# A change to a kernel

A Trainium2 kernel in raw Bass for eight cores. Each change is traced through the code before it is run; then its result is given, and at the end why.

## The inputs

From the reference program:

~~~python
kernel_name = 'mk_seq_postln_d1_jaxref_1024_7b060e'
def setup_inputs(seed: int = 0):
    np.random.seed(seed)
    _w = jnp.asarray
    def _L0_attn_setup():
        import jax, jax.numpy as jnp
        import numpy as np
        import math
        B, S, E, H = (2, 2048, 1024, 16)
        D = E // H
        WINDOW = 512
        EPS = 1e-05
        def _layernorm(x, gamma, beta):
            mu = jnp.mean(x, axis=-1, keepdims=True)
            var = jnp.var(x, axis=-1, keepdims=True)
            return (x - mu) * jax.lax.rsqrt(var + EPS) * gamma + beta
        key = jax.random.key(seed)
        ks = jax.random.split(key, 5)
        return {'x': jax.random.normal(ks[0], (B, S, E), jnp.float32), 'W_qkv': jax.random.normal(ks[1], (E, 3 * E), jnp.float32) * E ** (-0.5), 'b_qkv': jax.random.normal(ks[2], (3 * E,), jnp.float32) * 0.02, 'q_gamma': jnp.ones((D,), jnp.float32), 'q_beta': jnp.zeros((D,), jnp.float32), 'k_gamma': jnp.ones((D,), jnp.float32), 'k_beta': jnp.zeros((D,), jnp.float32), 'W_out': jax.random.normal(ks[3], (E, E), jnp.float32) * E ** (-0.5), 'b_out': jax.random.normal(ks[4], (E,), jnp.float32) * 0.02}
    _L0_attn_in = _L0_attn_setup()
    def _L0_ffn_setup():
        import jax, jax.numpy as jnp
        import numpy as np
        EPS_RMS = 1e-06
        EPS_ACT = 1e-05
        def simple_rms_norm(x):
            ms = jnp.mean(jnp.square(x), axis=-1, keepdims=True)
            return x * jax.lax.rsqrt(ms + EPS_RMS)
        def activation_quant(x):
            absmax = jnp.max(jnp.abs(jax.lax.stop_gradient(x)), axis=-1, keepdims=True)
            scale = 127.0 / jnp.clip(absmax, EPS_ACT, None)
            q = jnp.clip(jnp.round(x * scale), -128.0, 127.0) / scale
            return x + jax.lax.stop_gradient(q - x)
        key = jax.random.key(seed)
        k1, k2, k3 = jax.random.split(key, 3)
        B, S, D_IN, D_OUT = (8, 8192, 1024, 1024)
        x = jax.random.normal(k1, (B, S, D_IN), dtype=jnp.float32)
        w_int8 = jax.random.randint(k2, (D_OUT, D_IN), -128, 128, dtype=jnp.int32)
        weight_scale = jnp.float32(127.0 / 0.06)
        bias = jax.random.normal(k3, (D_OUT,), dtype=jnp.float32) * 0.01
        return {'x': x, 'w_int8': w_int8, 'weight_scale': weight_scale, 'bias': bias}
    _L0_ffn_in = _L0_ffn_setup()
    _d = {
        "L0_attn_x": _L0_attn_in["x"],
        "L0_attn_W_qkv": _L0_attn_in["W_qkv"],
        "L0_attn_b_qkv": _L0_attn_in["b_qkv"],
        "L0_attn_q_gamma": _L0_attn_in["q_gamma"],
        "L0_attn_q_beta": _L0_attn_in["q_beta"],
        "L0_attn_k_gamma": _L0_attn_in["k_gamma"],
        "L0_attn_k_beta": _L0_attn_in["k_beta"],
        "L0_attn_W_out": _L0_attn_in["W_out"],
        "L0_attn_b_out": _L0_attn_in["b_out"],
        "L0_ffn_w_int8": _L0_ffn_in["w_int8"],
        "L0_ffn_weight_scale": _L0_ffn_in["weight_scale"],
        "L0_ffn_bias": _L0_ffn_in["bias"],
    }
    _x0 = _d["L0_attn_x"]
    _d["L0_attn_x"] = jax.random.normal(jax.random.fold_in(jax.random.key(seed), 1), (8, 2048, 1024), dtype=_x0.dtype)
    del _x0
    return _d
~~~

## The kernel

This version passes the check below. Parts that the changes do not touch are left out, as marked.

~~~python
import numpy as np
import ml_dtypes
import contextlib
import math
import concourse.bass as bass
import concourse.mybir as mybir
from concourse.bass_utils import run_bass_kernel_spmd
F32 = mybir.dt.float32
BF16 = mybir.dt.bfloat16
I32 = mybir.dt.int32
AF = mybir.ActivationFunctionType
ALU = mybir.AluOpType
AX = mybir.AxisListType
BF16NP = ml_dtypes.bfloat16
S = 2048
E = 1024
H = 16
D = 64
NT = S // 128
NG = NT // 4
NP = NG * 8
ALPHA = 0.5
MAGIC = 12582912.0
DEN = 2.0 ** -60
NKEY = 63
FIRST, LAST = -4, 42
U_R4 = ([(4, 0, 0, 4)], "diag0")
U_R3 = ([(3, 0, 0, 4)], "far3")
U_R20 = ([(2, 0, 0, 3), (0, 384, 0, 1)], "far23")
U_R57 = ([(5, 0, 1, 3), (7, 384, 3, 1)], "diag03")
U_R16 = ([(1, 0, 0, 2), (6, 256, 2, 2)], "far1diag2")
U_R6 = ([(6, 256, 2, 2)], "diag2")
def units(g):
    return [U_R4, U_R57, U_R6] if g == 0 else [U_R4, U_R3, U_R20, U_R57, U_R16]
def base(p):
    return 3 * p if p < 8 else 24 + 5 * (p - 8)
def pv_units(s, j):
    out = []
    if 0 <= s < NP:
        out += [(s, i) for i in {3: [0, 1], 4: [2]}.get(j, [])]
    if 8 <= s - 1 < NP:
        out += [(s - 1, i) for i in {0: [3], 1: [4]}.get(j, [])]
    return out
def proj_tile(s):
    g, c = s // 8 - 1, s % 8
    return 4 * g + c - 1 if 1 <= c <= 4 and 0 <= g < NG else None
def ffn_tile(s):
    t = proj_tile(s - 4)
    return t
def chunk(s):
    return s + 4 if 0 <= s + 4 < NP else None
def v_unit(s):
    v = s + 4
    return (v // 8, v % 4, v % 8 // 4) if 0 <= v < NP else None
def build_nc():
    nc = bass.Bass("TRN2", target_bir_lowering=False)
    def dram(n, shape, dt_=F32):
        return nc.dram_tensor(n, shape, dt_, kind="ExternalInput").ap()
    d_x = dram("x", [S, E])
    d_xT = dram("xT", [NG, 128, 8, 512])
    d_wqk = dram("wqk", [8, 128, 8, 256])
    d_wv = dram("wv", [128, 8, E])
    d_wo = dram("wo", [128, 8, E])
    d_w8 = dram("w8", [128, 8, E], I32)
    d_cv = dram("cv", [128, 32])
    d_bo = dram("bo", [128, E])
    d_fb = dram("fb", [128, E])
    d_cb = dram("cb", [128, 896], BF16)
    d_pc = dram("pc", [128, 128])
    d_out = nc.dram_tensor("out", [S, E], F32, kind="ExternalOutput").ap()
    st = contextlib.ExitStack()
    with st:
        def sb(n, s, dt_):
            return st.enter_context(nc.sbuf_tensor(n, s, dt_)).ap()
        def ps(n, s, dt_):
            return st.enter_context(nc.psum_tensor(n, s, dt_)).ap()
        def sem(n):
            return st.enter_context(nc.semaphore(n))
        wqk = sb("wqk_s", [128, 8 * 8 * 256], BF16).rearrange("p (c k n) -> p c k n", k=8, n=256)
        wv = sb("wv_s", [128, 8 * E], BF16).rearrange("p (k n) -> p k n", n=E)
        wo = sb("wo_s", [128, 8 * E], BF16).rearrange("p (k n) -> p k n", n=E)
        wf = sb("wf_s", [128, 8 * E], BF16).rearrange("p (k n) -> p k n", n=E)
        xT = [sb("xT%d" % i, [128, 8 * 512], BF16).rearrange("p (k n) -> p k n", n=512)
              for i in range(2)]
# ... lines 85 to 89 left out
        xh_all = sb("xh", [128, 4 * E], F32)
        xh = [xh_all[:, i * E:(i + 1) * E] for i in range(4)]
        wst = [xh_all[:, i * 2048:(i + 1) * 2048] for i in range(2)]
# ... lines 93 to 103 left out
        bo = sb("bo_s", [128, E], BF16)
        fb = sb("fb_s", [128, E], BF16)
# ... lines 106 to 111 left out
        wmean = [sb("wmean%d" % i, [128, 32], F32) for i in range(2)]
        gmax = sb("gmax", [128, 8], F32)
        stats = [sb("stats%d" % i, [128, 32], F32) for i in range(4)]
        gq8, bq8, kap, eps5, eps6, lden = [hv[:, i:i + 1] for i in range(6)]
# ... lines 116 to 119 left out
        ov = [ps("ov%d" % i, [128, 512], F32) for i in range(2)]
        d0 = ps("d0", [128, 512], F32)
        d1 = ps("d1", [128, 512], F32)
        d1b = d1.bitcast(BF16)
        s_const = sem("const_in")
        s_wst = [sem("wst_in%d" % i) for i in range(2)]
        s_xT = [sem("xT_in%d" % i) for i in range(2)]
        s_wv, s_wo, s_w8, s_rep = sem("wv_in"), sem("wo_in"), sem("w8_in"), sem("rep_in")
        s_xh = [sem("xh_in%d" % i) for i in range(4)]
        s_o = [sem("out_done%d" % i) for i in range(4)]
        s_bmm = sem("bias_mm")
        s_z = sem("z_done")
        s_var = sem("var_done")
        s_gd = sem("guard_done")
        s_C = sem("shift_done")
        s_V = sem("v_done")
        s_S = sem("scores_done")
        s_pv = sem("pv_done")
        s_proj = sem("proj_done")
        s_q8T = sem("q8T_done")
        s_ffn = sem("ffn_done")
        s_dv = sem("dve_step")
        s_pre = sem("dve_prepared")
        s_cen = sem("w_centred")
        s_nq = sem("zq_read")
        s_nk = sem("zk_read")
        s_q8s = sem("q8s_ready")
        s_kp = sem("keys_ready")
        s_cr = sem("crep_ready")
        s_qp = sem("queries_ready")
        s_vev = sem("v_ready")
        s_at = sem("attn_ready")
        s_h = sem("h_ready")
        s_mv = sem("h_stats")
        s_mr = sem("h_shift")
        s_ms = sem("x1_ms")
# ... lines 156 to 166 left out
        s_rec = sem("rec_ready")
        s_r1 = sem("h_rstd")
        s_x1 = sem("x1_ready")
        s_r2 = sem("x1_rms")
        s_r3 = sem("y_rstd")
        s_pl = sem("pool_prepared")
        s_sq = sem("sq_ready")
        s_pm = sem("masked")
        s_bd = sem("bd_ready")
        s_xb = sem("xh_bias")
        s_xf = sem("x1_bias")
        def half(ap, h):
            return ap[:, h * 512:(h + 1) * 512]
        def both(ap, c0, c1):
            return ap.rearrange("p (h n) -> p h n", n=512)[:, :, c0:c1]
        def sync_program(e):
            e.dma_start(out=cv, in_=d_cv).then_inc(s_const, 16)
            e.dma_start(out=cb, in_=d_cb).then_inc(s_const, 16)
            e.dma_start(out=pc, in_=d_pc).then_inc(s_const, 16)
            for c in range(8):
                if c >= 2:
                    e.wait_ge(s_cen, c - 1)
                e.dma_start(out=wst[c % 2].rearrange("p (k n) -> p k n", n=256), in_=d_wqk[c]
                            ).then_inc(s_wst[c % 2], 16)
            for t in range(NT):
                if t < 4:
                    e.wait_ge(s_cen, 8)
                else:
                    e.wait_ge(s_out, t - 3)
                    e.dma_start(out=d_out[(t - 4) * 128:(t - 3) * 128, :], in_=xh[t % 4]
                                ).then_inc(s_o[t % 4], 16)
                    e.wait_ge(s_o[t % 4], 16 * (t // 4))
                e.dma_start(out=xh[t % 4], in_=d_x[t * 128:(t + 1) * 128, :]
                            ).then_inc(s_xh[t % 4], 16)
            for t in range(NT - 4, NT):
                e.wait_ge(s_out, t + 1)
                e.dma_start(out=d_out[t * 128:(t + 1) * 128, :], in_=xh[t % 4]
                            ).then_inc(s_o[t % 4], 16)
            for i in range(4):
                e.wait_ge(s_o[i], 16 * (NT // 4))
        def tensor_program(e):
            free = {}
            def take(bank):
                if bank in free:
                    e.wait_ge(*free[bank])
            def z(n, i):
                g, c = n // 8, n % 8
                take("d0")
                if i == 0:
                    e.wait_ge(s_xT[g % 2], 16 * (g // 2 + 1))
                    if g == 0:
                        e.wait_ge(s_cen, c + 1)
                for k in range(8):
                    m = e.matmul(d0, wqk[:, c, k, i * 128:(i + 1) * 128], xT[g % 2][:, k, :],
                                 start=(k == 0), stop=(k == 7))
                m.then_inc(s_z, 1)
                free["d0"] = (s_zb, 2 * n + i + 1)
            def var(n, i):
                take("d1")
                e.wait_ge(s_sq, 2 * n + i + 1)
                e.matmul(d1, blk, sq[i], start=True, stop=True).then_inc(s_var, 1)
                free["d1"] = (s_lnv, 2 * n + i + 1)
            def guard(n):
                take("d1")
                e.wait_ge(s_q8s, n + 1)
                e.wait_ge(s_bd, n + 1)
                for i in range(4):
                    m = e.matmul(d1[:, i * 128:(i + 1) * 128], q8s[:, i * 128:(i + 1) * 128],
                                 bd[:, i * 128:(i + 1) * 128], start=True, stop=True)
                m.then_inc(s_gd, 1)
                free["d1"] = (s_cr, n + 1)
            def shift(n):
                take("d1")
                for i in range(4):
                    m = e.matmul(d1[:, i * 128:(i + 1) * 128], crep[:, i * 128:(i + 1) * 128],
                                 id32, start=True, stop=True)
                m.then_inc(s_C, 1)
                free["d1"] = (s_qp, n + 1)
            def v(s):
                g, i, hf = v_unit(s)
                take("d0")
                if s == FIRST:
                    e.wait_ge(s_wv, 16)
                for k in range(8):
                    m = e.matmul(d0, xT[g % 2][:, k, i * 128:(i + 1) * 128], half(wv[:, k], hf),
                                 start=(k == 0), stop=(k == 7))
                m.then_inc(s_V, 1)
                free["d0"] = (s_vev, s + 5)
            def proj(t, hf):
                g, i = t // 4, t % 4
                take("d0")
                e.wait_ge(s_at, 8 * g + 8)
                for k in range(8):
                    m = e.matmul(d0, qa[g % 2][:, k, i * 128:(i + 1) * 128], half(wo[:, k], hf),
                                 start=(k == 0), stop=(k == 7))
                m.then_inc(s_proj, 1)
                free["d0"] = (s_h, 2 * t + hf + 1)
            def ffn(t, hf):
                take("d0")
                e.wait_ge(s_q8e, t + 1)
                if t == 0:
                    e.wait_ge(s_w8, 16)
                for k in range(8):
                    m = e.matmul(d0, q8T[t % 2][:, k * 128:(k + 1) * 128], half(wf[:, k], hf),
                                 start=(k == 0), stop=(k == 7))
                m.then_inc(s_ffn, 1)
                free["d0"] = (s_y, 2 * t + hf + 1)
            def q8_transposes(t):
                take("d1")
                e.wait_ge(s_q8, t + 1)
                for k in range(8):
                    m = e.transpose(d1b[:, k * 128:(k + 1) * 128],
                                    q8[t % 2][:, k * 128:(k + 1) * 128], ident)
                m.then_inc(s_q8T, 1)
                free["d1"] = (s_q8e, t + 1)
            def scores(p, u):
                g, c = p // 8, p % 8
                k = base(p) + u
                if u == 0:
                    e.wait_ge(s_qp, p + 1)
                if k >= 2:
                    e.wait_ge(s_exp, k - 1)
                for r, col, q0, nq in units(g)[u][0]:
                    slot = (4 * g - 4 + r) % 8
                    for h in range(2):
                        m = e.matmul(sc[k % 2][:, h * 512 + col:h * 512 + col + nq * 128],
                                     kT[64 * h:64 * h + 64, c, slot * 128:(slot + 1) * 128],
                                     qa[g % 2][64 * h:64 * h + 64, c, q0 * 128:(q0 + nq) * 128],
                                     start=True, stop=True)
                m.then_inc(s_S, 1)
            def pv(p, u):
                g, c = p // 8, p % 8
                k = base(p) + u
                if u == 0:
                    if p:
                        e.wait_ge(s_at, p)
                    e.wait_ge(s_vev, 8 * g + 4 * (c // 4) + 4)
                e.wait_ge(s_pm, k + 1)
                pieces = units(g)[u][0]
                last_u = len(units(g)) - 1
                for i, (r, col, q0, nq) in enumerate(pieces):
                    slot = (4 * g - 4 + r) % 8
                    for h in range(2):
                        m = e.matmul(ov[h][:, q0 * 128:(q0 + nq) * 128],
                                     vt[:, slot, c, 64 * h:64 * h + 128],
                                     pT[k % 4][:, h * 512 + col:h * 512 + col + nq * 128],
                                     start=(u == 0), stop=(u == last_u and i == len(pieces) - 1))
                m.then_inc(s_pv, 1)
            e.wait_ge(s_const, 48)
            e.matmul(d0[:, 0:16], pc, cv[:, 8:24], start=True, stop=True).then_inc(s_bmm, 1)
            free["d0"] = (s_pre, 2)
            for s in range(FIRST, LAST):
                n, vs = chunk(s), v_unit(s)
                tp, tf = proj_tile(s), ffn_tile(s)
                tq = proj_tile(s - 3)
                for j in range(5):
                    if 0 <= s < NP and j < len(units(s // 8)):
                        scores(s, j)
                    if n is not None and j < 2:
                        z(n, j)
                    if vs is not None and j == 2:
                        v(s)
                    if j >= 3 and tp is not None:
                        proj(tp, j - 3)
                    if j >= 3 and tf is not None:
                        ffn(tf, j - 3)
                    for p, u in pv_units(s, j):
                        pv(p, u)
                    if j == 0 and tq is not None:
                        q8_transposes(tq)
                    if n is not None and 1 <= j <= 2:
                        var(n, j - 1)
                    if j == 3 and chunk(s - 1) is not None:
                        guard(n - 1 if n is not None else NP - 1)
                    if j == 4 and chunk(s - 1) is not None:
                        e.wait_ge(s_cr, chunk(s - 1) + 1)
                        shift(chunk(s - 1))
                    if s == 4 and j >= 3:
                        take("d0")
                        e.wait_ge(s_wo, 16)
                        for k in range(8):
                            m = e.matmul(d0, bvr[:, k, :], half(wo[:, k], j - 3),
# ... lines 349 to 351 left out
        def vector_program(e):
            step = [0]
            def mark(i):
                step[0] += 1
                i.then_inc(s_dv, 1)
            def centre(c):
                w = wst[c % 2].rearrange("p (s u) -> p s u", u=64)
                wm = wmean[c % 2]
                e.wait_ge(s_wst[c % 2], 16 * (c // 2 + 1))
                mark(e.tensor_reduce(out=wm, in_=w, axis=AX.X, op=ALU.add))
                e.wait_ge(s_dv, step[0])
                mark(e.tensor_single_scalar(out=wm, in_=wm, scalar=1.0 / 64, op=ALU.mult))
                e.wait_ge(s_dv, step[0])
                e.tensor_tensor(
                    out=wqk[:, c].rearrange("p k (s u) -> p (k s) u", u=64), in0=w,
                    in1=wm.rearrange("p (s u) -> p s u", u=1).broadcast_to([128, 32, 64]),
                    op=ALU.subtract).then_inc(s_cen, 1)
            def scale_q(n):
                e.wait_ge(s_rstd, n + 1)
                e.tensor_mul(nrm, zb[0], half(lnv, 0)).then_inc(s_nq, 1)
            def queries(n):
                g, c = n // 8, n % 8
                e.wait_ge(s_nq, n + 1)
                if n:
                    e.wait_ge(s_gd, n)
                e.tensor_scalar(out=q8s, in0=nrm, scalar1=gq8, scalar2=bq8,
                                op0=ALU.mult, op1=ALU.add).then_inc(s_q8s, 1)
                e.wait_ge(s_q8s, n + 1)
                if g >= 2:
# ... lines 381 to 383 left out
            def keys(n):
                g, c = n // 8, n % 8
                e.wait_ge(s_q8s, n + 1)
                e.tensor_mul(nrm, zb[1], half(lnv, 1)).then_inc(s_nk, 1)
                e.wait_ge(s_nk, n + 1)
                if n >= 16:
                    e.wait_ge(s_S, base(n - 7))
                slot = (4 * g) % 8
                e.tensor_scalar(out=kT[:, c, slot * 128:(slot + 4) * 128], in0=nrm,
                                scalar1=ALPHA, scalar2=None, op0=ALU.add).then_inc(s_kp, 1)
            def guard_max(n):
                dv = d1.rearrange("p (s u) -> p s u", u=64)
                e.wait_ge(s_gd, n + 1)
                if n < 8:
                    mark(e.tensor_reduce(out=gmax[:, 0:2], in_=dv[:, 0:2, 0:1], axis=AX.X,
                                         op=ALU.max, negate=True))
                    mark(e.tensor_reduce(out=gmax[:, 2:8], in_=dv[:, 2:8, 0:NKEY], axis=AX.X,
                                         op=ALU.max, negate=True))
                else:
                    mark(e.tensor_reduce(out=gmax, in_=dv[:, :, 0:NKEY], axis=AX.X, op=ALU.max,
                                         negate=True))
                e.wait_ge(s_dv, step[0])
                if n:
                    e.wait_ge(s_C, n)
                else:
                    e.wait_ge(s_pre, 2)
                e.tensor_tensor(
                    out=crep.rearrange("p (s u) -> p s u", u=64),
                    in0=dv[:, :, 63:64].broadcast_to([128, 8, 64]),
                    in1=gmax.rearrange("p (s u) -> p s u", u=1).broadcast_to([128, 8, 64]),
                    op=ALU.add).then_inc(s_cr, 1)
            def shift_queries(n):
                q = qa[n // 8 % 2][:, n % 8, :]
                e.wait_ge(s_C, n + 1)
                e.tensor_add(q, d1, q).then_inc(s_qp, 1)
            def v_evict(s):
                g, i, hf = v_unit(s)
                e.wait_ge(s_V, s + 5)
                dst = vt[:, (4 * g + i) % 8, 4 * hf:4 * hf + 4, :].rearrange(
                    "p c (s u) -> p c s u", u=64)
                e.tensor_copy(out=dst[:, :, 0:3:2, :],
                              in_=d0.rearrange("p (c s u) -> p c s u", s=2, u=64)
                              ).then_inc(s_vev, 1)
            def attn_out(p):
                g, c = p // 8, p % 8
                e.wait_ge(s_rec, p + 1)
                for h in range(2):
                    r = slice(64 * h, 64 * h + 64)
                    m = e.tensor_mul(qa[g % 2][r, c, :], ov[h][r, :], rec[r, :])
                    if h == 0:
                        mark(m)
                    else:
                        m.then_inc(s_at, 1)
            def h_evict(t, hf):
                L = stats[t % 4]
                e.wait_ge(s_proj, 2 * t + hf + 1)
                if hf == 0:
                    e.wait_ge(s_xb, t + 1)
                h = half(xh[t % 4], hf)
                e.tensor_add(h, d0, h).then_inc(s_h, 1)
                e.wait_ge(s_h, 2 * t + hf + 1)
                mark(e.bn_stats(out=L[:, 6 * hf:6 * hf + 6], in_=h))
                if hf == 1:
                    e.wait_ge(s_dv, step[0])
                    e.bn_aggr(out=L[:, 12:14], in_=L[:, 0:12]).then_inc(s_mv, 1)
            def first_norm(t):
                L, x1 = stats[t % 4], xh[t % 4]
                e.wait_ge(s_r1, t + 1)
                e.tensor_scalar(out=L[:, 23:24], in0=L[:, 12:13], scalar1=L[:, 14:15],
                                scalar2=-1.0, op0=ALU.mult, op1=ALU.mult).then_inc(s_mr, 1)
                e.tensor_scalar(out=L[:, 15:16], in0=L[:, 13:14], scalar1=L[:, 14:15],
                                scalar2=L[:, 14:15], op0=ALU.mult, op1=ALU.mult
                                ).then_inc(s_ms, 1)
                e.wait_ge(s_x1, t + 1)
                mark(e.tensor_reduce(out=L[:, 17:18], in_=x1, axis=AX.X, op=ALU.max,
                                     apply_absolute_value=True))
            def quant_scales(t):
                L = stats[t % 4]
                e.wait_ge(s_r2, t + 1)
                e.wait_ge(s_dv, step[0])
                mark(e.tensor_scalar(out=L[:, 18:19], in0=L[:, 17:18], scalar1=L[:, 16:17],
                                     scalar2=1e-5, op0=ALU.mult, op1=ALU.max))
                e.wait_ge(s_dv, step[0])
                mark(e.reciprocal(out=L[:, 19:20], in_=L[:, 18:19]))
                mark(e.tensor_scalar(out=L[:, 21:22], in0=L[:, 18:19], scalar1=wsr,
                                     scalar2=1.0 / 127, op0=ALU.mult, op1=ALU.mult))
                e.wait_ge(s_dv, step[0] - 1)
                mark(e.tensor_scalar(out=L[:, 20:21], in0=L[:, 19:20], scalar1=L[:, 16:17],
                                     scalar2=127.0, op0=ALU.mult, op1=ALU.mult))
            def quantise(t):
                L, x1 = stats[t % 4], xh[t % 4]
                e.wait_ge(s_dv, step[0])
                if t:
                    e.wait_ge(s_q8, t)
                if t >= 2:
                    e.wait_ge(s_q8T, t - 1)
                for hf in range(2):
                    e.wait_ge(s_dv, step[0])
                    mark(e.tensor_scalar(out=qtmp, in0=half(x1, hf), scalar1=L[:, 20:21],
                                         scalar2=MAGIC, op0=ALU.mult, op1=ALU.add))
                    e.wait_ge(s_dv, step[0])
                    m = e.tensor_scalar(out=half(q8[t % 2], hf), in0=qtmp, scalar1=MAGIC,
                                        scalar2=None, op0=ALU.subtract)
                    if hf == 0:
                        mark(m)
                    else:
                        m.then_inc(s_q8, 1)
            def q8T_evict(t):
                e.wait_ge(s_q8T, t + 1)
                if t >= 2:
                    e.wait_ge(s_ffn, 2 * (t - 1))
                e.tensor_copy(out=q8T[t % 2], in_=d1b).then_inc(s_q8e, 1)
            def y_evict(t, hf):
                L = stats[t % 4]
# ... lines 498 to 501 left out
                e.scalar_tensor_tensor(out=y, in0=d0, scalar=L[:, 21:22], in1=y,
                                       op0=ALU.mult, op1=ALU.add).then_inc(s_y, 1)
                e.wait_ge(s_y, 2 * t + hf + 1)
                mark(e.bn_stats(out=L[:, 6 * hf:6 * hf + 6], in_=y))
                if hf == 1:
                    e.wait_ge(s_dv, step[0])
                    e.bn_aggr(out=L[:, 12:14], in_=L[:, 0:12]).then_inc(s_mv2, 1)
            def second_norm(t):
                L, y = stats[t % 4], xh[t % 4]
                e.wait_ge(s_r3, t + 1)
                e.tensor_scalar(out=y, in0=y, scalar1=L[:, 12:13], scalar2=L[:, 14:15],
                                op0=ALU.subtract, op1=ALU.mult).then_inc(s_out, 1)
            mark(e.memset(eps5, 1e-5))
            mark(e.memset(eps6, 1e-6))
# ... lines 516 to 519 left out
            mark(e.scalar_tensor_tensor(out=kap, in0=gk, scalar=-ALPHA, in1=cv[:, 3:4],
                                        op0=ALU.mult, op1=ALU.add))
            e.wait_ge(s_dv, step[0])
            mark(e.tensor_scalar(out=hv[:, 6:8], in0=cv[:, 5:7], scalar1=gk, scalar2=None,
                                 op0=ALU.mult))
            e.tensor_scalar(out=hv[:, 8:10], in0=cv[:, 5:7], scalar1=kap, scalar2=None,
                            op0=ALU.mult).then_inc(s_pre, 1)
            e.wait_ge(s_bmm, 1)
            e.tensor_copy(out=bqk, in_=d0[:, 0:16]).then_inc(s_pre, 1)
            centre(0)
            centre(1)
            for s in range(FIRST, LAST):
                n = chunk(s)
                m1, m2 = chunk(s - 1), chunk(s - 2)
                tp, tf = proj_tile(s), ffn_tile(s)
                tb, tq, to = proj_tile(s - 1), proj_tile(s - 3), ffn_tile(s - 1)
                if m1 is not None:
                    scale_q(m1)
                if m2 is not None:
                    shift_queries(m2)
                if m1 is not None:
                    queries(m1)
                    keys(m1)
                if tq is not None:
                    q8T_evict(tq)
                if s + 6 < 8:
                    centre(s + 6)
                if tb is not None:
                    first_norm(tb)
                if to is not None:
                    second_norm(to)
                if v_unit(s) is not None:
                    v_evict(s)
                if 0 <= s - 1 < NP:
                    attn_out(s - 1)
                if tb is not None:
                    quant_scales(tb)
                for hf in range(2):
                    if tp is not None:
                        h_evict(tp, hf)
                    if tf is not None:
                        y_evict(tf, hf)
                    if s == 4:
                        if hf == 0:
                            e.wait_ge(s_rep, 32)
                        e.wait_ge(s_bmm, 2 + hf)
                        e.tensor_add(half(bo, hf), d0, half(bo, hf)).then_inc(s_bo, 1)
                    if hf == 0 and m1 is not None:
                        guard_max(m1)
                if tb is not None:
                    quantise(tb)
                if s == -1:
                    e.tensor_copy(out=bvr, in_=cv[:, 24:32].rearrange("p (k u) -> p k u", u=1)
                                  .broadcast_to([128, 8, 128])).then_inc(s_pre, 1)
        def scalar_program(e):
            step = [0]
            def mark(i):
                step[0] += 1
                i.then_inc(s_ac, 1)
            def z_evict(n, i):
                e.wait_ge(s_z, 2 * n + i + 1)
                if n:
                    e.wait_ge(s_nk if i else s_nq, n)
                else:
                    e.wait_ge(s_pre, 2)
                col = 8 * i + n % 8
                e.activation(out=zb[i], in_=d0, func=AF.Identity, bias=bqk[:, col:col + 1]
                             ).then_inc(s_zb, 1)
            def ln_var(n, i):
                e.wait_ge(s_var, 2 * n + i + 1)
                e.activation(out=half(lnv, i), in_=d1, func=AF.Ln, bias=eps5).then_inc(s_lnv, 1)
            def exp_unit(p, u):
                k = base(p) + u
                e.wait_ge(s_S, k + 1)
                if k >= 4:
                    e.wait_ge(s_pv, k - 3)
                if units(p // 8)[u] is U_R6:
                    e.activation(out=both(pT[k % 4], 256, 512), in_=both(sc[k % 2], 256, 512),
                                 func=AF.Exp).then_inc(s_exp, 1)
                else:
                    e.activation(out=pT[k % 4], in_=sc[k % 2], func=AF.Exp).then_inc(s_exp, 1)
            def denominators(p):
                e.wait_ge(s_pv, base(p + 1))
                if p:
                    e.wait_ge(s_at, p)
                mark(e.activation(out=rec[0:64, :], in_=ov[0][64:128, :], func=AF.Ln,
                                  scale=DEN))
                mark(e.activation(out=rec[64:128, :], in_=ov[1][0:64, :], func=AF.Ln,
                                  scale=DEN))
                e.wait_ge(s_ac, step[0])
                e.activation(out=rec, in_=rec, func=AF.Exp, bias=lden, scale=-1.0).then_inc(s_rec, 1)
            def rstd(L, c_in, c_out, eps, ready):
                mark(e.activation(out=L[:, 22:23], in_=L[:, c_in:c_in + 1], func=AF.Ln, bias=eps))
                e.wait_ge(s_ac, step[0])
                e.activation(out=L[:, c_out:c_out + 1], in_=L[:, 22:23], func=AF.Exp, scale=-0.5
                             ).then_inc(ready, 1)
            def first_norm(t):
                L, x1 = stats[t % 4], xh[t % 4]
                e.wait_ge(s_mr, t + 1)
                e.activation(out=x1, in_=x1, func=AF.Identity, bias=L[:, 23:24],
                             scale=L[:, 14:15]).then_inc(s_x1, 1)
            for s in range(FIRST, LAST):
                n = chunk(s)
                tb, to = proj_tile(s - 1), ffn_tile(s - 1)
                if 0 <= s < NP:
                    exp_unit(s, 0)
                if tb is not None:
                    e.wait_ge(s_mv, tb + 1)
                    rstd(stats[tb % 4], 13, 14, eps5, s_r1)
                if to is not None:
                    e.wait_ge(s_mv2, to + 1)
                    rstd(stats[to % 4], 13, 14, eps5, s_r3)
                if n is not None:
                    z_evict(n, 0)
                if tb is not None:
                    first_norm(tb)
                if 0 <= s < NP:
                    exp_unit(s, 1)
                if n is not None:
                    z_evict(n, 1)
                    ln_var(n, 0)
                if 0 <= s - 1 < NP:
                    denominators(s - 1)
                if 0 <= s < NP:
                    exp_unit(s, 2)
                if n is not None:
                    ln_var(n, 1)
                if tb is not None:
                    e.wait_ge(s_ms, tb + 1)
                    rstd(stats[tb % 4], 15, 16, eps6, s_r2)
                if 8 <= s < NP:
                    exp_unit(s, 3)
                if n is not None:
                    e.wait_ge(s_lnv, 2 * n + 2)
                    e.activation(out=lnv, in_=lnv, func=AF.Exp, scale=-0.5).then_inc(s_rstd, 1)
                if 8 <= s < NP:
                    exp_unit(s, 4)
        def gpsimd_program(e):
            def square(n, i):
                e.wait_ge(s_zb, 2 * n + i + 1)
                if n:
                    e.wait_ge(s_var, 2 * n + i - 1)
                e.tensor_mul(sq[i], zb[i], zb[i]).then_inc(s_sq, 1)
            def mask(p, u):
                k = base(p) + u
                t = pT[k % 4]
                how = units(p // 8)[u][1]
                far, diag = masks[:, 0:128], masks[:, 256:384]
                e.wait_ge(s_exp, k + 1)
                def on(c0, c1, m):
                    w = c1 - c0
                    mb = m.rearrange("p (h n) -> p h n", h=1).broadcast_to([128, 2, w])
                    return e.tensor_mul(both(t, c0, c1), both(t, c0, c1), mb)
                if how == "diag0":
                    m = on(0, 128, diag)
                elif how == "far3":
                    m = on(384, 512, far)
                elif how == "far23":
                    m = on(256, 512, masks[:, 0:256])
                elif how == "far1diag2":
                    m = on(128, 384, masks[:, 128:384])
                elif how == "diag2":
                    m = on(256, 384, diag)
                else:
                    on(0, 128, diag)
                    m = on(384, 512, diag)
                m.then_inc(s_pm, 1)
            def guard_keys(n):
                g, c = n // 8, n % 8
                e.wait_ge(s_kp, n + 1)
                if n:
                    e.wait_ge(s_gd, n)
                src = kT[:, c, :].rearrange("p (i n) -> p i n", n=128)
                at = [((4 * g + i - 1) % 8 if g or i else 0) for i in range(4)]
                for h in range(2):
                    dst = bd.rearrange("p (i n) -> p i n", n=128)[:, :, 64 * h:64 * h + NKEY]
                    for i0, i1 in [(0, 1), (1, 4)]:
                        m = e.tensor_scalar(out=dst[:, i0:i1, :],
                                            in0=src[:, at[i0]:at[i0] + i1 - i0, 0:NKEY],
                                            scalar1=gkh[h], scalar2=kaph[h],
                                            op0=ALU.mult, op1=ALU.add)
                m.then_inc(s_bd, 1)
            def add_bias(t, row, ready):
                e.tensor_add(xh[t % 4], xh[t % 4], row).then_inc(ready, 1)
            e.dma_start(out=xT[0], in_=d_xT[0]).then_inc(s_xT[0], 16)
            e.dma_start(out=wv, in_=d_wv).then_inc(s_wv, 16)
            e.dma_start(out=xT[1], in_=d_xT[1]).then_inc(s_xT[1], 16)
            e.dma_start(out=bo, in_=d_bo).then_inc(s_rep, 16)
            e.dma_start(out=fb, in_=d_fb).then_inc(s_rep, 16)
            e.dma_start(out=wo, in_=d_wo).then_inc(s_wo, 16)
            e.dma_start(out=wf, in_=d_w8).then_inc(s_w8, 16)
            e.memset(vt[:, :, :, 64:128], 1.0)
            e.wait_ge(s_pre, 1)
            for h in range(2):
                col = bd.rearrange("p (i n) -> p i n", n=128)[:, :, 64 * h + 63:64 * h + 64]
                m = e.tensor_copy(out=col, in_=kaph[h].rearrange("p (i u) -> p i u", u=1)
                                  .broadcast_to([128, 4, 1]))
            m.then_inc(s_pl, 1)
            e.wait_ge(s_pl, 1)
            for s in range(FIRST, LAST):
                n, m1 = chunk(s), chunk(s - 1)
                tx, tg = proj_tile(s + 1), proj_tile(s - 2)
                if s >= 4 and s % 8 == 4 and s // 8 + 2 < NG:
                    g = s // 8 + 2
                    e.wait_ge(s_V, 8 * (g - 2) + 8)
                    e.wait_ge(s_z, 16 * (g - 2) + 16)
                    e.dma_start(out=xT[g % 2], in_=d_xT[g]).then_inc(s_xT[g % 2], 16)
                for j in range(5):
                    if n is not None and 1 <= j <= 2:
                        square(n, j - 1)
                    if j == 2 and m1 is not None:
                        guard_keys(m1)
                    if 0 <= s < NP and j < len(units(s // 8)):
                        mask(s, j)
                    if j == 3 and tx is not None:
                        if tx == 0:
                            e.wait_ge(s_bo, 2)
                        e.wait_ge(s_xh[tx % 4], 16 * (tx // 4 + 1))
                        add_bias(tx, bo, s_xb)
                    if j == 3 and tg is not None:
                        if tg == 0:
                            e.wait_ge(s_rep, 32)
                        e.wait_ge(s_q8, tg + 1)
                        add_bias(tg, fb, s_xf)
        with nc.Block() as block:
            @block.sync
            def _(e):
                sync_program(e)
            @block.tensor
            def _(e):
                tensor_program(e)
            @block.vector
            def _(e):
                vector_program(e)
            @block.scalar
            def _(e):
                scalar_program(e)
            @block.gpsimd
            def _(e):
                gpsimd_program(e)
    return nc
def constants():
    i = np.arange(128)
    far = (i[:, None] > i[None, :]).astype(np.float32)
    diag = (i[:, None] <= i[None, :]).astype(np.float32)
    eye = np.eye(128, dtype=np.float32)
    blk = (i[:, None] // 64 == i[None, :] // 64).astype(np.float32) / 64
    cb = np.concatenate([eye, eye / 32, blk, far, far, diag, diag], axis=1).astype(BF16NP)
    return cb, eye - blk
def kernel(L0_attn_x, L0_attn_W_qkv, L0_attn_b_qkv, L0_attn_q_gamma,
# ... lines 770 to 777 left out
    for i, a in enumerate([L0_attn_q_gamma, L0_attn_q_beta, L0_attn_k_gamma, L0_attn_k_beta]):
        cv[:, i] = np.tile(np.asarray(a, np.float32), 2)
# ... lines 780 to 783 left out
    def by_partition(a):
        return np.ascontiguousarray(a.reshape(8, 128, E).transpose(1, 0, 2))
    com = {
# ... lines 787 to 793 left out
        "bo": np.tile(np.asarray(L0_attn_b_out, np.float32), (128, 1)),
        "fb": np.tile(np.asarray(L0_ffn_bias, np.float32), (128, 1)),
# ... lines 796 to 804 left out
~~~

## The check

Each version is built for the chip and then run in the instruction-level simulator with its race detector on. The run must end, and the outputs must be finite and agree with the reference within bounds. A version can fail by a data race, a semaphore race, a deadlock, NaN or inf, wrong values, a read of memory that it has not written, or a refusal by the build. The simulator fills memory that was never written with NaN and refuses most reads of bytes that still belong to an earlier tile. The race detector takes semaphore waits and drains, with what follows from them, as order. Queue order serves between TensorE's matmuls and transposes, except in the row-tile case below; on another engine it does not order a compute instruction's write after an earlier compute instruction's read, whatever the distance. It also counts as data races, when nothing orders them, two engines on one PSUM bank and 32-partition quadrant, reads included; two matmuls from different row tiles of one tiling mode into one bank and quadrant; and two Pool instructions in which different Q7 cores both read or both write the same 16 partitions, the cores being counted from each operand's start partition. A wait on an engine's compute instruction covers its earlier compute instructions. Most reads of SBUF or PSUM bytes last written under another tensor's name are refused, padding included.

## Change 1, to the kernel above

~~~diff
--- before.py
+++ after.py
@@ -23,7 +23,7 @@
 MAGIC = 12582912.0
 DEN = 2.0 ** -60
 NKEY = 63
-FIRST, LAST = -4, 42
+FIRST, LAST = -3, 42
 U_R4 = ([(4, 0, 0, 4)], "diag0")
 U_R3 = ([(3, 0, 0, 4)], "far3")
 U_R20 = ([(2, 0, 0, 3), (0, 384, 0, 1)], "far23")
@@ -48,10 +48,10 @@
     t = proj_tile(s - 4)
     return t
 def chunk(s):
-    return s + 4 if 0 <= s + 4 < NP else None
-def v_unit(s):
-    v = s + 4
-    return (v // 8, v % 4, v % 8 // 4) if 0 <= v < NP else None
+    return s + 3 if 0 <= s + 3 < NP else None
+def v_units(s):
+    return [(v, v // 8, v % 4, v % 8 // 4)
+            for v in {-3: [], -2: [0, 1], -1: [2, 3]}.get(s, [s + 4]) if v < NP]
 def build_nc():
     nc = bass.Bass("TRN2", target_bir_lowering=False)
     def dram(n, shape, dt_=F32):
@@ -124,7 +124,8 @@
         s_const = sem("const_in")
         s_wst = [sem("wst_in%d" % i) for i in range(2)]
         s_xT = [sem("xT_in%d" % i) for i in range(2)]
-        s_wv, s_wo, s_w8, s_rep = sem("wv_in"), sem("wo_in"), sem("w8_in"), sem("rep_in")
+        s_wv = [sem("wv_in%d" % i) for i in range(2)]
+        s_wo, s_w8, s_rep = sem("wo_in"), sem("w8_in"), sem("rep_in")
         s_xh = [sem("xh_in%d" % i) for i in range(4)]
         s_o = [sem("out_done%d" % i) for i in range(4)]
         s_bmm = sem("bias_mm")
@@ -140,6 +141,7 @@
         s_ffn = sem("ffn_done")
         s_dv = sem("dve_step")
         s_pre = sem("dve_prepared")
+        s_wm = sem("w_mean")
         s_cen = sem("w_centred")
         s_nq = sem("zq_read")
         s_nk = sem("zk_read")
@@ -170,6 +172,7 @@
         s_r2 = sem("x1_rms")
         s_r3 = sem("y_rstd")
         s_pl = sem("pool_prepared")
+        s_cen2 = sem("w_centred_second_half")
         s_sq = sem("sq_ready")
         s_pm = sem("masked")
         s_bd = sem("bd_ready")
@@ -186,11 +189,13 @@
             for c in range(8):
                 if c >= 2:
                     e.wait_ge(s_cen, c - 1)
+                    e.wait_ge(s_cen2, c - 1)
                 e.dma_start(out=wst[c % 2].rearrange("p (k n) -> p k n", n=256), in_=d_wqk[c]
                             ).then_inc(s_wst[c % 2], 16)
             for t in range(NT):
                 if t < 4:
                     e.wait_ge(s_cen, 8)
+                    e.wait_ge(s_cen2, 8)
                 else:
                     e.wait_ge(s_out, t - 3)
                     e.dma_start(out=d_out[(t - 4) * 128:(t - 3) * 128, :], in_=xh[t % 4]
@@ -216,6 +221,7 @@
                     e.wait_ge(s_xT[g % 2], 16 * (g // 2 + 1))
                     if g == 0:
                         e.wait_ge(s_cen, c + 1)
+                        e.wait_ge(s_cen2, c + 1)
                 for k in range(8):
                     m = e.matmul(d0, wqk[:, c, k, i * 128:(i + 1) * 128], xT[g % 2][:, k, :],
                                  start=(k == 0), stop=(k == 7))
@@ -242,16 +248,15 @@
                                  id32, start=True, stop=True)
                 m.then_inc(s_C, 1)
                 free["d1"] = (s_qp, n + 1)
-            def v(s):
-                g, i, hf = v_unit(s)
+            def v(u, g, i, hf):
                 take("d0")
-                if s == FIRST:
-                    e.wait_ge(s_wv, 16)
+                if u % 4 == 0 and g == 0:
+                    e.wait_ge(s_wv[hf], 16)
                 for k in range(8):
                     m = e.matmul(d0, xT[g % 2][:, k, i * 128:(i + 1) * 128], half(wv[:, k], hf),
                                  start=(k == 0), stop=(k == 7))
                 m.then_inc(s_V, 1)
-                free["d0"] = (s_vev, s + 5)
+                free["d0"] = (s_vev, u + 1)
             def proj(t, hf):
                 g, i = t // 4, t % 4
                 take("d0")
@@ -316,7 +321,7 @@
             e.matmul(d0[:, 0:16], pc, cv[:, 8:24], start=True, stop=True).then_inc(s_bmm, 1)
             free["d0"] = (s_pre, 2)
             for s in range(FIRST, LAST):
-                n, vs = chunk(s), v_unit(s)
+                n = chunk(s)
                 tp, tf = proj_tile(s), ffn_tile(s)
                 tq = proj_tile(s - 3)
                 for j in range(5):
@@ -324,8 +329,9 @@
                         scores(s, j)
                     if n is not None and j < 2:
                         z(n, j)
-                    if vs is not None and j == 2:
-                        v(s)
+                    if j == 2:
+                        for vu in v_units(s):
+                            v(*vu)
                     if j >= 3 and tp is not None:
                         proj(tp, j - 3)
                     if j >= 3 and tf is not None:
@@ -358,14 +364,17 @@
                 w = wst[c % 2].rearrange("p (s u) -> p s u", u=64)
                 wm = wmean[c % 2]
                 e.wait_ge(s_wst[c % 2], 16 * (c // 2 + 1))
+                if c >= 2:
+                    e.wait_ge(s_cen2, c - 1)
                 mark(e.tensor_reduce(out=wm, in_=w, axis=AX.X, op=ALU.add))
                 e.wait_ge(s_dv, step[0])
-                mark(e.tensor_single_scalar(out=wm, in_=wm, scalar=1.0 / 64, op=ALU.mult))
-                e.wait_ge(s_dv, step[0])
+                e.tensor_single_scalar(out=wm, in_=wm, scalar=1.0 / 64, op=ALU.mult
+                                       ).then_inc(s_wm, 1)
+                e.wait_ge(s_wm, c + 1)
                 e.tensor_tensor(
-                    out=wqk[:, c].rearrange("p k (s u) -> p (k s) u", u=64), in0=w,
-                    in1=wm.rearrange("p (s u) -> p s u", u=1).broadcast_to([128, 32, 64]),
-                    op=ALU.subtract).then_inc(s_cen, 1)
+                    out=wqk[:, c, 0:4].rearrange("p k (s u) -> p (k s) u", u=64),
+                    in0=w[:, 0:16], in1=wm[:, 0:16].rearrange("p (s u) -> p s u", u=1)
+                    .broadcast_to([128, 16, 64]), op=ALU.subtract).then_inc(s_cen, 1)
             def scale_q(n):
                 e.wait_ge(s_rstd, n + 1)
                 e.tensor_mul(nrm, zb[0], half(lnv, 0)).then_inc(s_nq, 1)
@@ -416,9 +425,8 @@
                 q = qa[n // 8 % 2][:, n % 8, :]
                 e.wait_ge(s_C, n + 1)
                 e.tensor_add(q, d1, q).then_inc(s_qp, 1)
-            def v_evict(s):
-                g, i, hf = v_unit(s)
-                e.wait_ge(s_V, s + 5)
+            def v_evict(u, g, i, hf):
+                e.wait_ge(s_V, u + 1)
                 dst = vt[:, (4 * g + i) % 8, 4 * hf:4 * hf + 4, :].rearrange(
                     "p c (s u) -> p c s u", u=64)
                 e.tensor_copy(out=dst[:, :, 0:3:2, :],
@@ -447,13 +455,15 @@
                     e.wait_ge(s_dv, step[0])
                     e.bn_aggr(out=L[:, 12:14], in_=L[:, 0:12]).then_inc(s_mv, 1)
             def first_norm(t):
-                L, x1 = stats[t % 4], xh[t % 4]
+                L = stats[t % 4]
                 e.wait_ge(s_r1, t + 1)
                 e.tensor_scalar(out=L[:, 23:24], in0=L[:, 12:13], scalar1=L[:, 14:15],
                                 scalar2=-1.0, op0=ALU.mult, op1=ALU.mult).then_inc(s_mr, 1)
                 e.tensor_scalar(out=L[:, 15:16], in0=L[:, 13:14], scalar1=L[:, 14:15],
                                 scalar2=L[:, 14:15], op0=ALU.mult, op1=ALU.mult
                                 ).then_inc(s_ms, 1)
+            def abs_max(t):
+                L, x1 = stats[t % 4], xh[t % 4]
                 e.wait_ge(s_x1, t + 1)
                 mark(e.tensor_reduce(out=L[:, 17:18], in_=x1, axis=AX.X, op=ALU.max,
                                      apply_absolute_value=True))
@@ -527,12 +537,11 @@
             e.wait_ge(s_bmm, 1)
             e.tensor_copy(out=bqk, in_=d0[:, 0:16]).then_inc(s_pre, 1)
             centre(0)
-            centre(1)
             for s in range(FIRST, LAST):
-                n = chunk(s)
                 m1, m2 = chunk(s - 1), chunk(s - 2)
                 tp, tf = proj_tile(s), ffn_tile(s)
-                tb, tq, to = proj_tile(s - 1), proj_tile(s - 3), ffn_tile(s - 1)
+                tb, tc, tq, to = (proj_tile(s - 1), proj_tile(s - 2), proj_tile(s - 3),
+                                  ffn_tile(s - 1))
                 if m1 is not None:
                     scale_q(m1)
                 if m2 is not None:
@@ -542,18 +551,19 @@
                     keys(m1)
                 if tq is not None:
                     q8T_evict(tq)
-                if s + 6 < 8:
-                    centre(s + 6)
-                if tb is not None:
-                    first_norm(tb)
+                if s + 4 < 8:
+                    centre(s + 4)
+                if tc is not None:
+                    quant_scales(tc)
+                    quantise(tc)
                 if to is not None:
                     second_norm(to)
-                if v_unit(s) is not None:
-                    v_evict(s)
+                for vu in v_units(s):
+                    v_evict(*vu)
                 if 0 <= s - 1 < NP:
                     attn_out(s - 1)
                 if tb is not None:
-                    quant_scales(tb)
+                    first_norm(tb)
                 for hf in range(2):
                     if tp is not None:
                         h_evict(tp, hf)
@@ -567,7 +577,7 @@
                     if hf == 0 and m1 is not None:
                         guard_max(m1)
                 if tb is not None:
-                    quantise(tb)
+                    abs_max(tb)
                 if s == -1:
                     e.tensor_copy(out=bvr, in_=cv[:, 24:32].rearrange("p (k u) -> p k u", u=1)
                                   .broadcast_to([128, 8, 128])).then_inc(s_pre, 1)
@@ -623,43 +633,51 @@
                 tb, to = proj_tile(s - 1), ffn_tile(s - 1)
                 if 0 <= s < NP:
                     exp_unit(s, 0)
-                if tb is not None:
-                    e.wait_ge(s_mv, tb + 1)
-                    rstd(stats[tb % 4], 13, 14, eps5, s_r1)
+                if n is not None:
+                    z_evict(n, 0)
                 if to is not None:
                     e.wait_ge(s_mv2, to + 1)
                     rstd(stats[to % 4], 13, 14, eps5, s_r3)
-                if n is not None:
-                    z_evict(n, 0)
-                if tb is not None:
-                    first_norm(tb)
                 if 0 <= s < NP:
                     exp_unit(s, 1)
                 if n is not None:
                     z_evict(n, 1)
                     ln_var(n, 0)
+                if tb is not None:
+                    e.wait_ge(s_mv, tb + 1)
+                    rstd(stats[tb % 4], 13, 14, eps5, s_r1)
                 if 0 <= s - 1 < NP:
                     denominators(s - 1)
                 if 0 <= s < NP:
                     exp_unit(s, 2)
                 if n is not None:
                     ln_var(n, 1)
-                if tb is not None:
-                    e.wait_ge(s_ms, tb + 1)
-                    rstd(stats[tb % 4], 15, 16, eps6, s_r2)
                 if 8 <= s < NP:
                     exp_unit(s, 3)
                 if n is not None:
                     e.wait_ge(s_lnv, 2 * n + 2)
                     e.activation(out=lnv, in_=lnv, func=AF.Exp, scale=-0.5).then_inc(s_rstd, 1)
+                if tb is not None:
+                    first_norm(tb)
                 if 8 <= s < NP:
                     exp_unit(s, 4)
+                if tb is not None:
+                    e.wait_ge(s_ms, tb + 1)
+                    rstd(stats[tb % 4], 15, 16, eps6, s_r2)
         def gpsimd_program(e):
             def square(n, i):
                 e.wait_ge(s_zb, 2 * n + i + 1)
                 if n:
                     e.wait_ge(s_var, 2 * n + i - 1)
                 e.tensor_mul(sq[i], zb[i], zb[i]).then_inc(s_sq, 1)
+            def centre(c):
+                w = wst[c % 2].rearrange("p (s u) -> p s u", u=64)
+                wm = wmean[c % 2]
+                e.wait_ge(s_wm, c + 1)
+                e.tensor_tensor(
+                    out=wqk[:, c, 4:8].rearrange("p k (s u) -> p (k s) u", u=64),
+                    in0=w[:, 16:32], in1=wm[:, 16:32].rearrange("p (s u) -> p s u", u=1)
+                    .broadcast_to([128, 16, 64]), op=ALU.subtract).then_inc(s_cen2, 1)
             def mask(p, u):
                 k = base(p) + u
                 t = pT[k % 4]
@@ -702,12 +720,6 @@
             def add_bias(t, row, ready):
                 e.tensor_add(xh[t % 4], xh[t % 4], row).then_inc(ready, 1)
             e.dma_start(out=xT[0], in_=d_xT[0]).then_inc(s_xT[0], 16)
-            e.dma_start(out=wv, in_=d_wv).then_inc(s_wv, 16)
-            e.dma_start(out=xT[1], in_=d_xT[1]).then_inc(s_xT[1], 16)
-            e.dma_start(out=bo, in_=d_bo).then_inc(s_rep, 16)
-            e.dma_start(out=fb, in_=d_fb).then_inc(s_rep, 16)
-            e.dma_start(out=wo, in_=d_wo).then_inc(s_wo, 16)
-            e.dma_start(out=wf, in_=d_w8).then_inc(s_w8, 16)
             e.memset(vt[:, :, :, 64:128], 1.0)
             e.wait_ge(s_pre, 1)
             for h in range(2):
@@ -716,10 +728,21 @@
                                   .broadcast_to([128, 4, 1]))
             m.then_inc(s_pl, 1)
             e.wait_ge(s_pl, 1)
+            centre(0)
             for s in range(FIRST, LAST):
                 n, m1 = chunk(s), chunk(s - 1)
+                if s == -3:
+                    e.dma_start(out=wv[:, :, 0:512], in_=d_wv[:, :, 0:512]).then_inc(s_wv[0], 16)
+                if s == -1:
+                    e.dma_start(out=wv[:, :, 512:E], in_=d_wv[:, :, 512:E]).then_inc(s_wv[1], 16)
+                    e.dma_start(out=xT[1], in_=d_xT[1]).then_inc(s_xT[1], 16)
+                if s == 1:
+                    e.dma_start(out=bo, in_=d_bo).then_inc(s_rep, 16)
+                    e.dma_start(out=fb, in_=d_fb).then_inc(s_rep, 16)
+                    e.dma_start(out=wo, in_=d_wo).then_inc(s_wo, 16)
+                    e.dma_start(out=wf, in_=d_w8).then_inc(s_w8, 16)
                 tx, tg = proj_tile(s + 1), proj_tile(s - 2)
-                if s >= 4 and s % 8 == 4 and s // 8 + 2 < NG:
+                if s >= 5 and s % 8 == 5 and s // 8 + 2 < NG:
                     g = s // 8 + 2
                     e.wait_ge(s_V, 8 * (g - 2) + 8)
                     e.wait_ge(s_z, 16 * (g - 2) + 16)
@@ -727,6 +750,8 @@
                 for j in range(5):
                     if n is not None and 1 <= j <= 2:
                         square(n, j - 1)
+                    if j == 1 and s + 4 < 8:
+                        centre(s + 4)
                     if j == 2 and m1 is not None:
                         guard_keys(m1)
                     if 0 <= s < NP and j < len(units(s // 8)):
~~~

### Trace

1. Hunks in order.
- FIRST becomes -3. `chunk` becomes s+3. `v_unit` becomes the list `v_units`: none at s=-3, [0,1] at -2, [2,3] at -1, then s+4.
- `s_wv` splits in two; `s_wm` and `s_cen2` are new.
- Sync and `z` also wait on `s_cen2`.
- `v` takes (u,g,i,hf), waits `s_wv[hf]`, frees d0 on `s_vev` u+1.
- Vector `centre` keeps k 0:4 of wqk; Pool `centre` writes k 4:8.
- Vector `first_norm` loses its abs-max to `abs_max`; `quant_scales` and `quantise` move one slot later.
- Scalar reorders r1, r3, `first_norm` and r2.
- Pool spreads its weight and xT[1] DMAs over s=-3, -1 and 1, and reloads xT at s%8==5.

2. Does the split centring cover all of wqk[:, c]? `w` is [128,32,64], with row s = 4k + column block. Vector takes rows 0:16 for k 0:4, Pool rows 16:32 for k 4:8. Operands are SBUF, fp32 in and bf16 out, so nothing puts Pool on PSUM. `z` waits `s_cen` and `s_cen2` at c+1. Covered.

3. Can wst or wm be overwritten early? DMA c=2 into wst[0] waits `s_cen` 1 and `s_cen2` 1. Vector `centre(2)` waits `s_cen2, c - 1` = 1 before reducing into wmean[0], and its `s_wst` wait of 32 follows the DMA that waited for Vector's own earlier reader. Pool reads w and wm after `s_wm` c+1, itself after Vector's `s_wst` wait. The xh loads wait for 8 on both counts. Closed.

4. Does the centring order hang? Vector: centre(0), then centre(1) at s=-3, centre(2) at -2, centre(7) at 3. Pool: centre(0), then the same indices at j=1. At s=-2 Vector reaches centre(2) after scale_q(0), which needs only Pool's s=-3 squares. Pool's square(1,0) needs z(1,0), whose eviction needs s_nq 1. No cycle.

5. The V units in the prologue. At s=-2 the tensor queue runs z(1,0), z(1,1), var(1,0), v(0), v(1), var(1,1). v(1) takes d0 at s_vev 1, given by `v_evict(0)` after keys(0), and Vector then goes on to `v_evict(1)`. At s=-1 units 2 and 3 repeat this. pv(0,0) at s=0 wants s_vev 4, available. Unit 4 at s=0 has hf=1 and waits `s_wv[1]` 16, whose DMA Pool issues at s=-1. wv is covered.

6. The moved normalisation. Take tile 0: proj at s=9, r1 and both `first_norm`s at 10, `abs_max` at the end of 10, r2 at the end of scalar 10, `quant_scales` and `quantise` at 11, Pool's `add_bias(tg)` at 11 waiting `s_q8` 1, transposes at 12, ffn at 13. abs_max waits s_x1 1, and scalar reaches that after s_mr 1. Scalar's exp4 at s=10 follows `first_norm`, whose s_mr comes after attn_out(9), which needs denominators(9), issued earlier in scalar 10. No cycle appears. The scratch L[:,22:23] is rewritten by r2 only after s_ms, which follows s_r1, so that reuse is ordered.

7. Who orders the xT loads before their readers now that `chunk` and `v_units` differ in offset? The printed body of `v` is `take("d0")`, the wait `if u % 4 == 0 and g == 0: e.wait_ge(s_wv[hf], 16)`, eight matmuls on `xT[g % 2][:, k, i * 128:(i + 1) * 128]`, and the increment. It never waits on s_xT. The only such wait is in `z`: `e.wait_ge(s_xT[g % 2], 16 * (g // 2 + 1))` at i==0.
- Group 0: z(0,0) at s=-3 waits s_xT[0] 16; v(0) comes at s=-2. Ordered.
- Group 1: `v_units(4)` gives u=8, so g=1, i=0, hf=0, reading xT[1]. In that iteration `chunk(4)` = 7, so z is still group 0 and waits on s_xT[0]. z(8,0), the first wait on s_xT[1], comes at s=5. Before the change chunk(4) was 8, and z(8,0) at j=0 stood ahead of v at j=2.

8. Might another wait cover the xT[1] load transitively? Pool issues it at s=-1 with completion on s_xT[1] alone, and no printed program but `z` waits on that semaphore. Pool's later semaphores (s_pm, s_bd, s_sq) tell that the DMA was issued, not that it landed. The Trainium skill's DMA page gives the completion semaphore at its full count as the ordering an author has, and says DMAs through one queue do not order each other, so the s_wv[1] wait does not help either. The bias matmuls at s=4 with their s_wo wait start at j=3, after v(8) at j=2. The left-out tensor lines follow those matmuls, so they lie after v(8). Nothing orders the write of xT[1] before v(8).

9. The same at a later group. Pool reloads xT[0] with group 2 at s=5, after s_V 8 and s_z 16, so write-after-read is good: z(7) is at s=4 and v(7) at s=3. v(16) reads xT[0] at s=12, while z(16,0), waiting s_xT[0] 32, runs at s=13. v(24) at s=20 precedes z(24,0) at s=21 likewise. Three groups have the gap.

10. Remaining places. `keys(n)` for n>=16 waits `s_S` base(n-7), which covers the scores it protects against, those of pair n-8. The guard in `queries` is partly left out; queries(16) moves from s=13 to s=14, after the group 0 projections at s=12. vt overwrites for s>=0 keep their place after pv_units j=0,1. s_rep is still waited at its full 32. No further fault shows.

11. Weighing. The certain fault is the unordered pair: the xT[1] DMA write against the matmuls of v(8) at s=4, repeated for xT[0] at s=12 and xT[1] at s=20. The load is issued five iterations early, so the values would probably be right and NaN unlikely, but between this load and a matmul the race detector accepts only waits and drains, with what follows from them, as order. No deadlock was found. The forecast is a data race on xT, first at unit 8.

Verdict before the run: it fails with a data race (chance of passing: 4 in 100).

### Result

The version failed with a data race.

~~~text
RaceCondition: Single-core race (core 0)
READ(xT1) without proper synchronization with prior op WRITE(xT1) that updates xT_in1 to 16, but this READ only waited on xT_in1 >= 0. The prior op is SDMA packets on SWDGE queue 0 (qPoolDynamic) engines 0,1,2,3,4,5,6,7,8,9,10,11,12,13,14,15 (#3 on engine 0).
Prior Instruction I-6684 :  PL DMACopy out=[dt.bfloat16@xT1_set:[[4096, 128], [1, 4096]]] in=[dt.float32@xT_set+524288:[[4096, 128], [1, 4096]]] queue=qPoolDynamic mode=Copy oob_is_err=True cce_op=AluOpType.bypass single_packet=False ant_dge_precooked=False  update:S[xT_in1]+=16
Current Instruction I-619 :  PE Matmult out=[dt.float32@d0_set:[[512, 128], [1, 512]]] in=[dt.bfloat16@wv_s_set:[[8192, 128], [1, 512]], dt.bfloat16@xT1_set:[[4096, 128], [1, 128]]] start_tensor_calc=True stop_tensor_calc=False tile_size=(128, 128) tile_position=(0, 0) 
~~~

## Trying a fix

Steps 7 to 9 found this. The message's write is Pool's load of `xT[1]`, which raises `xT_in1` to 16; its reader is a PE matmul on `wv_s` and `xT1` into `d0`, unit 8's, with `xT_in1 >= 0`. `v` must itself wait at each group's first unit, which also covers units 16 and 24.

~~~diff
--- before.py
+++ after.py
@@ -251,4 +251,6 @@
             def v(u, g, i, hf):
                 take("d0")
+                if u % 8 == 0:
+                    e.wait_ge(s_xT[g % 2], 16 * (g // 2 + 1))
                 if u % 4 == 0 and g == 0:
                     e.wait_ge(s_wv[hf], 16)
~~~

Units 0, 8, 16 and 24 now wait for counts 16, 16, 32 and 32 on their buffer, and later units follow in the tensor queue. The loads are issued at s=-1, 5 and 13, before readers at s=4, 12 and 20, and wait only for older matmuls, so no cycle arises. The next load of a buffer follows `s_V` of its last readers, so the new waits bring no semaphore race. The risk left is a second fault that this one hid, perhaps in the moved normalisation or left-out lines. Chance of passing: 88 in 100.

The patched version passed the check.

The pass confirms that the wait in `v` orders the `xT` loads before the V matmuls, and that no hang or second fault shows in the simulator; the patched version was not run on a chip. The patch cures the fault and gives up no part of the change. At unit 0 the wait adds nothing, since z(0,0) already asks for `s_xT[0]` 16. Units 16 and 24 were not reported before it.

## Why change 1 failed

The rule is both the checker's and the Trainium skill's DMA page's: only the full completion count says that the data landed. Before the change `chunk(s)` and `v_unit(s)` both used s + 4, so the wait in `z` at j = 0 stood in the tensor queue ahead of each group's first V unit at j = 2. A chip has no order without it either: a late load would leave the matmuls reading what the buffer held before it, though the DMA is issued at s = -1 and would likely land first (not run).

The trace in hindsight. The forecast was right. Step 7 decided it by comparing `chunk(4)` = 7 with V unit 8, and step 8 ruled out an indirect order; both hold. The message settles the `xT[1]` pair at unit 8. The gaps of step 9, at V units 16 and 24, follow from the code, were not reported, and are closed in the patched version by the same wait. Its pass also answers, for the checker, the doubts about hangs and buffer reuse in steps 3 to 6 and 10. Step 10 leaned on the partly left-out `queries`. Step 11's guess that the values would probably be right was not run.

To carry over. When a change shifts one of two loops that read the same DMA-filled buffer, find which loop carries the completion wait. Then check, at every buffer switch, that each read of the other loop is still ordered after that wait, as by a later place in the same engine's queue, or has a wait of its own.
